# Expert-capacity ranking: reordered row-group pairs, one more group on the Scalar engine, new homes for the comparison buffers, shorter slot chain

A Trainium2 kernel in raw Bass, reviewed for correctness before it was run.

## The reference

~~~python
import numpy as np
import jax
import jax.numpy as jnp
def _softmax(x, axis=-1):
    return jax.nn.softmax(x, axis=axis)
def _gelu(x):
    return jax.nn.gelu(x, approximate=True)
def _silu(x):
    return jax.nn.silu(x)
def _sigmoid(x):
    return jax.nn.sigmoid(x)
def _layernorm(x, axis=-1, eps=1e-05):
    m = jnp.mean(x, axis=axis, keepdims=True)
    v = jnp.var(x, axis=axis, keepdims=True)
    return (x - m) / jnp.sqrt(v + eps)
def _scatter_add(tgt, idx, src, axis=0):
    return tgt.at[idx].add(src)
def _segment_sum(src, seg, n):
    return jax.ops.segment_sum(src, seg, n)
kernel_name = 'mk_vit_tower_d1_tok_img768_r4_cad461'
def setup_inputs(seed: int=0):
    np.random.seed(seed)
    _w = jnp.asarray
    def _rec_inputs():
        import jax
        import jax.numpy as jnp
        _rk = jax.random.key(seed)
        x = -0.00016672 + 0.999947 * jax.random.normal(jax.random.fold_in(_rk, 1), (64, 3, 96, 96), jnp.float32)
        return x
    x = _rec_inputs()
    def _L0_tok_setup():
        import jax, jax.numpy as jnp
        import numpy as np
        B, C, H, W = (64, 3, 96, 96)
        P = 16
        NH, NW = (H // P, W // P)
        N = NH * NW
        PATCH_DIM = C * P * P
        DIM = 192
        def _layernorm(x, g, b, eps=1e-05):
            mu = jnp.mean(x, axis=-1, keepdims=True)
            var = jnp.var(x, axis=-1, keepdims=True)
            return (x - mu) * jax.lax.rsqrt(var + eps) * g + b
        key = jax.random.key(seed)
        ks = jax.random.split(key, 8)
        img = jax.random.normal(ks[0], (B, C, H, W), dtype=jnp.float32)
        ln1_g = jnp.ones((PATCH_DIM,), jnp.float32)
        ln1_b = jnp.zeros((PATCH_DIM,), jnp.float32)
        W_lin = jax.random.normal(ks[1], (PATCH_DIM, DIM), jnp.float32) / np.sqrt(PATCH_DIM)
        b_lin = jnp.zeros((DIM,), jnp.float32)
        ln2_g = jnp.ones((DIM,), jnp.float32)
        ln2_b = jnp.zeros((DIM,), jnp.float32)
        pos_embedding = jax.random.normal(ks[2], (1, N + 1, DIM), jnp.float32)
        cls_token = jax.random.normal(ks[3], (1, 1, DIM), jnp.float32)
        return {'img': img, 'ln1_g': ln1_g, 'ln1_b': ln1_b, 'W_lin': W_lin, 'b_lin': b_lin, 'ln2_g': ln2_g, 'ln2_b': ln2_b, 'pos_embedding': pos_embedding, 'cls_token': cls_token}
    _L0_tok_all = _L0_tok_setup()
    _L0_tok_in = {k: v for k, v in _L0_tok_all.items() if k in ('ln1_g', 'ln1_b', 'W_lin', 'b_lin', 'ln2_g', 'ln2_b', 'pos_embedding', 'cls_token')}
    del _L0_tok_all
    def _L0_attn_setup():
        import jax, jax.numpy as jnp
        import numpy as np
        B, T, D = (2, 512, 192)
        H, K, V = (8, 64, 96)
        F = 32
        def positional_features(positions, feature_size, seq_length):
            nb = feature_size // 2
            pow_rate = np.exp(np.log(seq_length + 1) / nb).astype(np.float32)
            center_widths = pow_rate ** jnp.arange(1, nb + 1, dtype=jnp.float32) - 1.0
            emb = (center_widths[None, :] > jnp.abs(positions)[:, None]).astype(jnp.float32)
            return jnp.concatenate([emb, jnp.sign(positions)[:, None] * emb], axis=-1)
        def relative_shift(x):
            b, h, t1, t2 = x.shape
            x = jnp.pad(x, ((0, 0), (0, 0), (0, 0), (1, 0)))
            x = x.reshape(b, h, t2 + 1, t1)[:, :, 1:, :].reshape(b, h, t1, t2)
            return x[..., :(t2 + 1) // 2]
        key = jax.random.key(seed)
        ks = jax.random.split(key, 9)
        w = lambda k, shape: jax.random.normal(k, shape, jnp.float32) * 0.02
        return {'x': jax.random.normal(ks[0], (B, T, D), jnp.float32), 'Wq': w(ks[1], (D, H * K)), 'Wk': w(ks[2], (D, H * K)), 'Wv': w(ks[3], (D, H * V)), 'Wrk': w(ks[4], (F, H * K)), 'r_w_bias': w(ks[5], (H, K)), 'r_r_bias': w(ks[6], (H, K)), 'Wo': w(ks[7], (H * V, D)), 'bo': jnp.zeros((D,), jnp.float32)}
    _L0_attn_all = _L0_attn_setup()
    _L0_attn_in = {k: v for k, v in _L0_attn_all.items() if k in ('Wq', 'Wk', 'Wv', 'Wrk', 'r_w_bias', 'r_r_bias', 'Wo', 'bo')}
    del _L0_attn_all
    def _L0_ffn_setup():
        import jax, jax.numpy as jnp
        import numpy as np
        DIM = 192
        NUM_EXPERTS = 8
        TOP_K = 2
        MLP_RATIO = 4
        CAPACITY_RATIO = 1.25
        key = jax.random.key(seed)
        ks = jax.random.split(key, 6)
        B, N, C = (16, 256, DIM)
        H = MLP_RATIO * C
        s_in = 1.0 / np.sqrt(C)
        s_h = 1.0 / np.sqrt(H)
        return {'x': jax.random.normal(ks[0], (B, N, C), dtype=jnp.float32), 'Wg': jax.random.normal(ks[1], (C, NUM_EXPERTS), dtype=jnp.float32) * s_in, 'W1': jax.random.normal(ks[2], (NUM_EXPERTS, C, H), dtype=jnp.float32) * s_in, 'b1': jnp.zeros((NUM_EXPERTS, H), dtype=jnp.float32), 'W2': jax.random.normal(ks[3], (NUM_EXPERTS, H, C), dtype=jnp.float32) * s_h, 'b2': jnp.zeros((NUM_EXPERTS, C), dtype=jnp.float32)}
    _L0_ffn_all = _L0_ffn_setup()
    _L0_ffn_in = {k: v for k, v in _L0_ffn_all.items() if k in ('Wg', 'W1', 'b1', 'W2', 'b2')}
    del _L0_ffn_all
    return {'x': x, 'L0_tok_ln1_g': _L0_tok_in['ln1_g'], 'L0_tok_ln1_b': _L0_tok_in['ln1_b'], 'L0_tok_W_lin': _L0_tok_in['W_lin'], 'L0_tok_b_lin': _L0_tok_in['b_lin'], 'L0_tok_ln2_g': _L0_tok_in['ln2_g'], 'L0_tok_ln2_b': _L0_tok_in['ln2_b'], 'L0_tok_pos_embedding': _L0_tok_in['pos_embedding'], 'L0_tok_cls_token': _L0_tok_in['cls_token'], 'L0_attn_Wq': _L0_attn_in['Wq'], 'L0_attn_Wk': _L0_attn_in['Wk'], 'L0_attn_Wv': _L0_attn_in['Wv'], 'L0_attn_Wrk': _L0_attn_in['Wrk'], 'L0_attn_r_w_bias': _L0_attn_in['r_w_bias'], 'L0_attn_r_r_bias': _L0_attn_in['r_r_bias'], 'L0_attn_Wo': _L0_attn_in['Wo'], 'L0_attn_bo': _L0_attn_in['bo'], 'L0_ffn_Wg': _L0_ffn_in['Wg'], 'L0_ffn_W1': _L0_ffn_in['W1'], 'L0_ffn_b1': _L0_ffn_in['b1'], 'L0_ffn_W2': _L0_ffn_in['W2'], 'L0_ffn_b2': _L0_ffn_in['b2']}
def reference(x, L0_tok_ln1_g, L0_tok_ln1_b, L0_tok_W_lin, L0_tok_b_lin, L0_tok_ln2_g, L0_tok_ln2_b, L0_tok_pos_embedding, L0_tok_cls_token, L0_attn_Wq, L0_attn_Wk, L0_attn_Wv, L0_attn_Wrk, L0_attn_r_w_bias, L0_attn_r_r_bias, L0_attn_Wo, L0_attn_bo, L0_ffn_Wg, L0_ffn_W1, L0_ffn_b1, L0_ffn_W2, L0_ffn_b2):
    import jax
    import jax.numpy as jnp
    def _L0_tok_ref(img, ln1_g, ln1_b, W_lin, b_lin, ln2_g, ln2_b, pos_embedding, cls_token):
        import jax, jax.numpy as jnp
        import numpy as np
        B, C, H, W = (64, 3, 96, 96)
        P = 16
        NH, NW = (H // P, W // P)
        N = NH * NW
        PATCH_DIM = C * P * P
        DIM = 192
        def _layernorm(x, g, b, eps=1e-05):
            mu = jnp.mean(x, axis=-1, keepdims=True)
            var = jnp.var(x, axis=-1, keepdims=True)
            return (x - mu) * jax.lax.rsqrt(var + eps) * g + b
        b = img.shape[0]
        x = img.reshape(b, C, NH, P, NW, P)
        x = jnp.transpose(x, (0, 2, 4, 3, 5, 1))
        x = x.reshape(b, N, PATCH_DIM)
        x = _layernorm(x, ln1_g, ln1_b)
        x = jnp.einsum('bnp,pd->bnd', x, W_lin) + b_lin
        x = _layernorm(x, ln2_g, ln2_b)
        cls = jnp.broadcast_to(cls_token, (b, 1, DIM))
        x = jnp.concatenate([cls, x], axis=1)
        x = x + pos_embedding[:, :N + 1]
        return x
    def _L0_attn_ref(x, Wq, Wk, Wv, Wrk, r_w_bias, r_r_bias, Wo, bo):
        import jax, jax.numpy as jnp
        import numpy as np
        B, T, D = (2, 512, 192)
        H, K, V = (8, 64, 96)
        F = 32
        def positional_features(positions, feature_size, seq_length):
            nb = feature_size // 2
            pow_rate = np.exp(np.log(seq_length + 1) / nb).astype(np.float32)
            center_widths = pow_rate ** jnp.arange(1, nb + 1, dtype=jnp.float32) - 1.0
            emb = (center_widths[None, :] > jnp.abs(positions)[:, None]).astype(jnp.float32)
            return jnp.concatenate([emb, jnp.sign(positions)[:, None] * emb], axis=-1)
        def relative_shift(x):
            b, h, t1, t2 = x.shape
            x = jnp.pad(x, ((0, 0), (0, 0), (0, 0), (1, 0)))
            x = x.reshape(b, h, t2 + 1, t1)[:, :, 1:, :].reshape(b, h, t1, t2)
            return x[..., :(t2 + 1) // 2]
        b, t, _ = x.shape
        q = (x @ Wq).reshape(b, t, H, K).transpose(0, 2, 1, 3) * K ** (-0.5)
        k = (x @ Wk).reshape(b, t, H, K).transpose(0, 2, 1, 3)
        v = (x @ Wv).reshape(b, t, H, V).transpose(0, 2, 1, 3)
        content = jnp.einsum('bhtk,bhsk->bhts', q + r_w_bias[None, :, None, :], k)
        positions = jnp.arange(-t + 1, t, dtype=jnp.float32)
        pos_emb = positional_features(positions, F, t)
        r_k = (pos_emb @ Wrk).reshape(2 * t - 1, H, K)
        rel = jnp.einsum('bhtk,rhk->bhtr', q + r_r_bias[None, :, None, :], r_k)
        rel = relative_shift(rel)
        attn = jax.nn.softmax(content + rel, axis=-1)
        out = jnp.einsum('bhts,bhsv->bhtv', attn, v)
        out = out.transpose(0, 2, 1, 3).reshape(b, t, H * V)
        return out @ Wo + bo
    def _L0_ffn_ref(x, Wg, W1, b1, W2, b2):
        import jax, jax.numpy as jnp
        import numpy as np
        DIM = 192
        NUM_EXPERTS = 8
        TOP_K = 2
        MLP_RATIO = 4
        CAPACITY_RATIO = 1.25
        B, N, C = x.shape
        E = W1.shape[0]
        K = TOP_K
        T = B * N
        cap = int(CAPACITY_RATIO * T * K / E)
        xf = x.reshape(T, C)
        logits = xf @ Wg
        topv, topi = jax.lax.top_k(logits, K)
        w = jax.nn.softmax(topv, axis=-1)
        priority = w[:, 0]
        order = jnp.argsort(-priority)
        e_ids = topi[order].reshape(T * K)
        w_ord = w[order].reshape(T * K)
        tok_rep = jnp.repeat(order, K)
        oh = jax.nn.one_hot(e_ids, E, dtype=jnp.int32)
        pos = (jnp.cumsum(oh, axis=0) * oh).sum(-1) - 1
        keep = pos < cap
        slot = jnp.where(keep, e_ids * cap + pos, E * cap)
        buf = jnp.zeros((E * cap + 1, C), xf.dtype).at[slot].set(xf[tok_rep])
        buf_e = buf[:E * cap].reshape(E, cap, C)
        h = jax.nn.gelu(jnp.einsum('ecd,edh->ech', buf_e, W1) + b1[:, None, :], approximate=False)
        out = jnp.einsum('ech,ehd->ecd', h, W2) + b2[:, None, :]
        out_flat = jnp.concatenate([out.reshape(E * cap, C), jnp.zeros((1, C), xf.dtype)], axis=0)
        y_assign = out_flat[slot] * (w_ord * keep.astype(xf.dtype))[:, None]
        y = jnp.zeros((T, C), xf.dtype).at[tok_rep].add(y_assign)
        return y.reshape(B, N, C)
    h = _L0_tok_ref(x, L0_tok_ln1_g, L0_tok_ln1_b, L0_tok_W_lin, L0_tok_b_lin, L0_tok_ln2_g, L0_tok_ln2_b, L0_tok_pos_embedding, L0_tok_cls_token)
    h = h + _L0_attn_ref(_layernorm(h, axis=-1), L0_attn_Wq, L0_attn_Wk, L0_attn_Wv, L0_attn_Wrk, L0_attn_r_w_bias, L0_attn_r_r_bias, L0_attn_Wo, L0_attn_bo)
    h = h + _L0_ffn_ref(_layernorm(h, axis=-1), L0_ffn_Wg, L0_ffn_W1, L0_ffn_b1, L0_ffn_W2, L0_ffn_b2)
    return h
_drawn_inputs = setup_inputs
def setup_inputs(seed=0):
    import zlib
    import numpy as np
    out = dict(_drawn_inputs(seed))
    spreads = {'L0_tok_ln1_g': (1.0, 0.2),
     'L0_tok_ln1_b': (0.0, 0.1),
     'L0_tok_b_lin': (0.0, 0.1),
     'L0_tok_ln2_g': (1.0, 0.2),
     'L0_tok_ln2_b': (0.0, 0.1),
     'L0_attn_bo': (0.0, 0.1),
     'L0_ffn_b1': (0.0, 0.1),
     'L0_ffn_b2': (0.0, 0.1)}
    factors = {'L0_attn_Wq': 6.086,
     'L0_attn_Wk': 4.636,
     'L0_attn_Wrk': 8.0,
     'L0_attn_r_w_bias': 7.579,
     'L0_attn_r_r_bias': 8.0}
    for name, (base, spread) in spreads.items():
        noise = np.random.default_rng([zlib.crc32(name.encode()), seed]).standard_normal(out[name].shape)
        drawn = base * np.exp(spread * noise) if base else spread * noise
        out[name] = jnp.asarray(drawn.astype(out[name].dtype))
    for name, factor in factors.items():
        out[name] = (out[name] * factor).astype(out[name].dtype)
    return out
~~~

## The kernel before

This version passed the check below.

Parts that the change does not touch are left out, as marked.

~~~python
from contextlib import ExitStack
import numpy as np
import concourse.bass as bass
from concourse import mybir
F32 = mybir.dt.float32
BF16 = mybir.dt.bfloat16
I32 = mybir.dt.int32
ALU = mybir.AluOpType
ACT = mybir.ActivationFunctionType
AX = mybir.AxisListType
B, C, IMG, PATCH = 64, 3, 96, 16
NH = IMG // PATCH
D = 192
T = NH * NH + 1
H, K, V, F = 8, 64, 96, 32
R = 2 * T - 1
E, HID = 8, 4 * D
CAP = int(1.25 * B * T * 2 / E)
EPS = 1e-5
IPG = 3
G = IPG * T
NG = -(-B // IPG)
STEPS = NG // 2
ROWS = NG * G
LAST = B * T - (NG - 1) * G
G2 = 2 * G
KD = D // 2
HB = H // 2
WIDE = 640
SKEW = WIDE - 1
REL_IMG = T * SKEW
SPLIT = 96
PD = C * PATCH * PATCH
PC = PD // 128
XF = NH * PD
ZR = 8
TAIL = 4
XW = D + TAIL
NT = -(-CAP // 128)
HALF = CAP // 2
HC = HID // 128
N_EARLY, N_CONST, N_AW = 5, 18, 10
UNITS = NH * NH // 2
N_FILL = 2 + -(-(2 * ROWS // ZR) // 128) + (2 * ROWS % ZR > 0)
RT = 7
HALF_ULP = 2.0 ** -25
BIG = 1.0e6
assert NG % 2 == 0 and 36 * WIDE + H * R <= REL_IMG
def head_at(j):
    return j % HB * 2 + j // HB
def is_step(s, n):
    return isinstance(s, int) and s == n
def tile_rows(i):
    return min(128, CAP - 128 * i)
def build(nc, x, ln1_g, ln1_b, W_lin, b_lin, ln2_g, ln2_b, pos_embedding, cls_token,
          Wq, Wk, Wv, Wrk, r_w_bias, r_r_bias, Wo, bo, Wg, W1, b1, W2, b2,
          c_ident, c_block, c_ind, c_pos, c_iota, c_upper, c_real, c_tok, c_blank, out):
    h_dram = nc.dram_tensor("h_tokens", [ROWS, D], F32).ap()
    rel_dram = nc.dram_tensor("rel_scores", [NG * IPG * REL_IMG + WIDE], F32).ap()
    xbuf = nc.dram_tensor("routed_rows", [E * CAP, XW], F32).ap()
    ybuf = nc.dram_tensor("expert_out", [2 * ROWS, D], F32).ap()
    with ExitStack() as ctx:
        def sb(name, shape, dt=F32):
            return ctx.enter_context(nc.sbuf_tensor(name, shape, dt))
        def sem(name):
            return ctx.enter_context(nc.semaphore(name))
        PS = ctx.enter_context(nc.psum_tensor("PS", [128, 8, 512], F32))
# ... lines 68 to 87 left out
        clsP = sb("clsP", [64, D])
        wq = sb("wq", [KD, 2, H * K])
        wk = sb("wk", [KD, 2, H * K])
        wv = sb("wv", [KD, 2, H * V])
        wrk = sb("wrk", [F, H * K])
        rk = sb("rk", [128, HB, R])
# ... lines 94 to 96 left out
        boB = sb("boB", [G, D])
        wg = sb("wg", [KD, 2, E])
        def carve(memory):
            at = [0]
            def piece(parts, n, dt=F32):
                words = n if dt is F32 else n // 2
                a, at[0] = at[0], at[0] + words
                assert at[0] <= memory.shape[1]
                v = memory[0:parts, a:a + words]
                return v if dt is F32 else v.bitcast(dt)
            return piece
        wide = sb("wide", [128, (NH // 2) * XF])
        xv = wide[:, :].rearrange("p (j w f) -> p j w f", j=NH // 2, w=NH)
        piece = carve(wide)
        xT = piece(KD, 2 * G2).rearrange("p (k n) -> p k n", k=2)
        qw = piece(128, HB * G2).rearrange("p (m n) -> p m n", m=HB)
        qr = piece(128, HB * G2).rearrange("p (m n) -> p m n", m=HB)
        kT = piece(128, HB * G2).rearrange("p (m n) -> p m n", m=HB)
        v_sb = piece(G, 2 * H * V).rearrange("p (g n) -> p g n", g=2)
        rel = piece(G, 2 * H * R).rearrange("p (g n) -> p g n", g=2)
        relw = piece(G, 2 * H * T).rearrange("p (g n) -> p g n", g=2)
        sc = piece(G, 2 * H * T).rearrange("p (g n) -> p g n", g=2)
        pb = piece(G, 2 * H * G).rearrange("p (g n) -> p g n", g=2)
        pT = piece(G, 2 * H * G).rearrange("p (g n) -> p g n", g=2)
        o_sb = piece(G, 2 * H * V).rearrange("p (g n) -> p g n", g=2)
        oT = piece(128, 2 * HC * G).rearrange("p (g n) -> p g n", g=2)
        piece = carve(wide)
        hT = [piece(128, HC * CAP).rearrange("p (c n) -> p c n", c=HC) for _ in range(2)]
        piece = carve(wide)
        prow = piece(G, ROWS)
        before = piece(G, 2 * ROWS, BF16).rearrange("p (a i n) -> p a i n", a=2, i=NG)
        sgn = piece(G, RT * ROWS, BF16).rearrange("p (j i n) -> p j i n", j=RT, i=NG)
        piece = carve(wide)
        ycat = piece(G, 8 * D).rearrange("p (a b c d) -> p a b c d", a=2, b=2, c=2)
        res = piece(G, 4 * D).rearrange("p (a c d) -> p a c d", a=2, c=2)
        narrow = sb("narrow", [128, 60 * D])
        piece = carve(narrow)
        W_raw = piece(128, PC * D).rearrange("p (c d) -> p c d", c=PC)
        W_cen = piece(128, PC * D).rearrange("p (c d) -> p c d", c=PC)
        posB = piece(128, NH * NH // 2 * D).rearrange("p (j n) -> p j n", j=NH // 2)
        xTt = piece(128, 2 * 6 * 128).rearrange("p (a c n) -> p a c n", a=2, c=6)
        zt = piece(128, UNITS * D).rearrange("p (j w d) -> p j w d", j=NH // 2, w=NH)
        piece = carve(narrow)
        xe = piece(128, 2 * NT * XW).rearrange("p (a n w) -> p a n w", a=2, n=NT)
        xeT = piece(KD, 2 * CAP).rearrange("p (k n) -> p k n", k=2)
        w1s = piece(KD, 4 * HID).rearrange("p (a k n) -> p a k n", a=2, k=2)
        w2s = piece(128, 2 * HC * D).rearrange("p (a c d) -> p a c d", a=2, c=HC)
        ye_memory = piece(128, 2 * NT * D)
        ye = ye_memory.rearrange("p (a n d) -> p a n d", a=2, n=NT)
        piece = carve(ye_memory)
        own = piece(G, ROWS, BF16).rearrange("p (j n) -> p j n", j=NG)
        bn1 = sb("bn1", [128, NH // 2, NH, 2, 6])
        mv1 = sb("mv1", [128, NH // 2, NH, 2])
        ve1 = sb("ve1", [128, NH // 2, NH])
        rs1 = sb("rs1", [128, NH // 2, NH])
        bnt = sb("bnt", [128, NH // 2, NH, 6])
        mvt = sb("mvt", [128, NH // 2, NH, 2])
        vet = sb("vet", [128, NH // 2, NH])
        rst = sb("rst", [128, NH // 2, NH])
        nhalf = sb("nhalf", [128, NH])
        h_all = sb("h_all", [G, NG + 2, D])
        xr_all = sb("xr_all", [G, NG, XW])
        xn = sb("xn", [G, 2, D])
        xn2 = sb("xn2", [G, 2, D])
        xnT = sb("xnT", [KD, 2, G2])
        st = sb("st", [G, 6])
        mv = sb("mv", [G, 2, 2])
        ve = sb("ve", [G, 2])
        rs = sb("rs", [G, 2])
        st2 = sb("st2", [G, 6])
        mv2 = sb("mv2", [G, 2, 2])
        ve2 = sb("ve2", [G, 2])
# ... lines 169 to 180 left out
        l2 = sb("l2", [G, NG, E])
        ex = sb("ex", [G, NG])
        w01 = sb("w01", [G, 2, NG])
        prio = sb("prio", [G, NG])
        prio_up = sb("prio_up", [G, NG])
        prio_dn = sb("prio_dn", [G, NG])
        nudged = sb("nudged", [G, NG, G])
        lower_by = sb("lower_by", [G, G])
        ohh = sb("ohh", [G, NG, E], BF16)
        ohn = sb("ohn", [G, NG, E], BF16)
        ohs = sb("ohs", [G, E])
        ohsb = sb("ohsb", [G, E], BF16)
        onesb = sb("onesb", [G, G], BF16)
        base = sb("base", [G, 2, NG])
        tmp4 = sb("tmp4", [G, 2, 2, E])
        posk = sb("posk", [G, 2, NG])
        keep = sb("keep", [G, 2, NG])
        slot = sb("slot", [G, 2, NG])
        sloti = sb("sloti", [G, 2, NG], I32)
        b1s = sb("b1s", [128, 2, HC])
        b2s = sb("b2s", [128, 2, D])
        wb2 = sb("wb2", [128, 2, NT, D])
        first = sb("first", [128, 2, NT])
        wsel = sb("wsel", [128, 2, NT])
        wtmp = sb("wtmp", [128, 2, NT])
        dst = sb("dst", [128, 2, NT])
        dsti = sb("dsti", [128, 2, NT], I32)
        s_const = sem("const_loaded")
        s_early = sem("tok_weights_loaded")
        s_x = [[sem(f"x_loaded{j}_{f}") for f in range(2)] for j in range(NH // 2)]
        s_aw = sem("attn_weights_loaded")
        s_set = sem("memsets_done")
        s_setv = sem("dve_consts_done")
        s_gw = sem("gw_done")
        s_mean = sem("colmean_psum")
        s_rkp = sem("rk_psum")
        s_wc = sem("w_centred")
        s_rk = sem("rk_ready")
        s_xrc = [sem(f"routed_rows_copied{g}") for g in range(2)]
        s_cls = sem("cls_ready")
        s_tT = sem("tok_transposed")
        s_tTa = sem("tok_evac_act")
        s_tz = sem("tok_product")
# ... lines 224 to 305 left out
        def _(sp):
# ... lines 307 to 349 left out
            sp.dma_start(xbuf[0:n0].rearrange("(p n) w -> p n w", p=128),
                         bc(blank[:, :].rearrange("p (a w) -> p a w", a=1), [128, n0 // 128, XW])).then_inc(s_fill, 16)
            sp.dma_start(xbuf[n0:E * CAP], blank[0:E * CAP - n0, :]).then_inc(s_fill, 16)
            nz = 2 * ROWS // ZR
            for a in range(0, nz, 128):
# ... lines 355 to 357 left out
            if 2 * ROWS % ZR:
                sp.dma_start(ybuf[nz * ZR:2 * ROWS], zeros[0:2 * ROWS % ZR, 0:D]).then_inc(s_fill, 16)
            hv = h_dram[0:B * T, :].rearrange("(b t) d -> b t d", t=T)
            for j in range(NH // 2):
# ... lines 362 to 366 left out
                if j == 0:
                    sp.wait_ge(s_cls, 1)
                    sp.dma_start(hv[:, 0, :], clsP[:, :]).then_inc(s_ho[0], 16)
                    sp.dma_start(h_dram[B * T:ROWS, :], zeros[0:ROWS - B * T, 0:D]).then_inc(s_ho[0], 16)
            for j in range(NH // 2):
                sp.wait_ge(s_ho[j], 64 if j == 0 else 32)
            hg = h_dram.rearrange("(g p) d -> p g d", p=G)
            for a, b_ in ((0, 2), (2, NG)):
                sp.dma_start(h_all[0:SPLIT, a:b_], hg[0:SPLIT, a:b_]).then_inc(s_h, 16)
                sp.dma_start(h_all[SPLIT:G, a:b_], hg[SPLIT:G, a:b_]).then_inc(s_h, 16)
                sp.wait_ge(s_h, 32 if a == 0 else 64)
            def rows_of(start, n, pitch):
                return rel_dram[bass.ds(start, n * pitch)].rearrange("(p w) -> p w", w=pitch)[:, 0:H * R]
# ... lines 380 to 404 left out
            def load_rows(e, p):
# ... lines 406 to 409 left out
                sp.dma_start(xe[0:CAP - full * 128, p, full],
                             xbuf[bass.ds(e * CAP + full * 128, CAP - full * 128)]).then_inc(s_ex[p], 16)
            for p in range(2):
                load_weights(p, p)
# ... lines 414 to 417 left out
            with sp.Fori(1, E // 2) as i:
                for p in range(2):
                    e = i * 2 + p
                    sp.wait_ge(s_ye, NT * (e - 1))
                    load_weights(e, p)
                    load_rows(e, p)
            yv = ybuf.rearrange("(k g p) d -> p k g d", k=2, p=G)
            for p in range(2):
                sp.wait_ge(s_ys[p], 16 * NT * (E // 2))
            def load_y(s, p):
                for k in range(2):
# ... lines 429 to 453 left out
        def _(pe):
# ... lines 455 to 565 left out
            def scores(s, first):
                for g in range(2):
# ... lines 568 to 573 left out
                    else:
                        if g == 0:
                            pe.wait_ge(s_re[1], 1)
                        else:
                            pe.wait_ge(s_k, 2)
                    for n in range(2):
# ... lines 580 to 596 left out
            def gate_rows(s, n):
                pe.wait_ge(s_v[1], n)
                for g in range(2):
                    pe.wait_ge(s_xr[g], s + 1)
                    for k in range(2):
                        last = pe.transpose(PS[0:KD, 2, k * G2 + g * G:k * G2 + (g + 1) * G],
                                            xn2[:, g, k * KD:(k + 1) * KD], ident[0:G, 0:G])
                last.then_inc(s_xrp, 1)
            def gate(s):
                pe.wait_ge(s_xrT, s + 1)
                for g in range(2):
                    for k in range(2):
                        last = pe.matmul(PS[0:G, 3, g * E:(g + 1) * E], xnT[:, k, g * G:(g + 1) * G], wg[:, k, :],
                                         start=(g == 0 and k == 0), stop=(k == 1), skip_group_check=True)
                last.then_inc(s_lp, 1)
            def fronts(s):
                return STEPS if isinstance(s, int) and s == STEPS - 1 else s + 2
            rows_transposed(0, True)
            front(0, True)
            scores(0, True)
            rows_transposed(1, False)
            def step(s):
                front(s, False)
                back(s - 1)
                scores(s, False)
                gate_rows(s - 1, s + 1)
                rows_transposed(s + 1, False)
                gate(s - 1)
            step(1)
            with pe.Fori(2, STEPS) as s:
                step(s)
            back(STEPS - 1)
            gate_rows(STEPS - 1, STEPS)
            gate(STEPS - 1)
            pe.wait_ge(s_prio, 1)
            for g in range(NG):
                last = pe.transpose(PS[0:G, g // 4, (g % 4) * G:(g % 4 + 1) * G],
                                    bc(prio[:, g:g + 1], [G, G]), ident[0:G, 0:G])
                if g % 4 == 3 or g == NG - 1:
                    last.then_inc(s_pbp, 1)
            for j in range(NG):
                at = PS[0:G, 6 + j // 2 % 2, j % 2 * E:(j % 2 + 1) * E]
                if j < NG - RT:
                    pe.wait_ge(s_bef, j + 1)
                if j == 0:
                    pe.wait_ge(s_own, 1)
                if j % 2 == 0 and j >= 4:
                    pe.wait_ge(s_slot, j // 2 - 1)
                if j == NG - RT:
                    pe.wait_ge(s_sgn, 1)
                for i in range(NG):
                    if i == j or j < NG - RT:
                        lhsT = own[:, j, :] if i == j else before[:, j % 2, i, :]
                        last = pe.matmul(at, lhsT, ohb[:, i, :],
                                         start=(j % 2 == 0 and i == 0), stop=True, skip_group_check=True)
                    else:
                        last = pe.matmul(at, sgn[:, j - (NG - RT), i, :], ohh[:, i, :],
                                         start=(j % 2 == 0 and i == 0), stop=True, skip_group_check=True)
                if j >= NG - RT:
                    pe.matmul(at, onesb[:, :], ohsb[:, :], start=False, stop=True, skip_group_check=True)
                    last = pe.matmul(at, onesb[:, :], ohn[:, j, :], start=False, stop=True, skip_group_check=True)
                last.then_inc(s_cnt, 1)
            def expert(i2, p, first):
                e = i2 * 2 + p
                pe.wait_ge(s_ex[p], i2 * 32 + 32)
                for k in range(2):
                    for i in range(NT):
                        n = tile_rows(i)
                        last = pe.transpose(PS[0:KD, 2 * k + i // 4, 128 * (i % 4):128 * (i % 4) + n],
                                            xe[0:n, p, i, k * KD:(k + 1) * KD], ident[0:n, 0:n])
                last.then_inc(s_xep, 1)
                pe.wait_ge(s_ew[p], i2 * 64 + 64)
                pe.wait_ge(s_xea, e + 1)
                pe.wait_ge(s_xed, e + 1)
                per = 2 * HC
                for c in range(HC):
                    for n in range(2):
                        u = 2 * c + n
                        bank = 4 + u % 4
                        if u >= 4:
                            pe.wait_ge(s_hg, e * per + u - 3)
                        elif u < 2 and not first:
                            pe.wait_ge(s_ye, e * NT - 1 + u)
                        for k in range(2):
                            last = pe.matmul(PS[:, bank, 0:HALF], w1s[:, p, k, c * 128:(c + 1) * 128],
                                             xeT[:, k, n * HALF:(n + 1) * HALF], start=(k == 0), stop=(k == 1))
                        last.then_inc(s_hp, 1)
                for i in range(NT):
                    bank = 4 + i % 4
                    n = tile_rows(i)
                    if i >= 4:
                        pe.wait_ge(s_ye, e * NT + i - 3)
                    else:
                        pe.wait_ge(s_hg, e * per + per)
                    for c in range(HC):
# ... lines 692 to 700 left out
        def _(act):
# ... lines 702 to 707 left out
            def rows_transposed(s):
                act.wait_ge(s_xTp, s + 1)
                nc.scalar.copy(xT[:, :, :].rearrange("p k n -> p (k n)"), PS[0:KD, 0, 0:2 * G2]).then_inc(s_xT, 1)
            def front(s, first):
                for m2 in range(2):
# ... lines 713 to 741 left out
            def gate(s):
                act.wait_ge(s_xrp, s + 1)
                nc.scalar.copy(xnT[:, :, :].rearrange("p k n -> p (k n)"), PS[0:KD, 2, 0:2 * G2]).then_inc(s_xrT, 1)
            act.wait_ge(s_aw, 16 * N_AW)
            rows_transposed(0)
# ... lines 747 to 764 left out
            for b_ in range(3, -(-NG // 4)):
                act.wait_ge(s_pbp, b_ + 1)
                n = min(4, NG - 4 * b_) * G
                last = nc.scalar.copy(prow[:, b_ * 4 * G:b_ * 4 * G + n], PS[0:G, b_, 0:n])
# ... lines 769 to 794 left out
        def _(dve):
# ... lines 796 to 814 left out
            def ln1_end(j):
# ... lines 816 to 818 left out
                ch(last)
                v.tensor_scalar(ve1[:, j, :], mv1[:, j, :, 1], EPS, None, ALU.add).then_inc(s_v1, 1)
            for w in range(NH // 2):
                ln1_stats(0, w)
# ... lines 823 to 830 left out
            def ln2_stats(j):
# ... lines 832 to 837 left out
                ch(last)
                v.tensor_scalar(vet[:, j, :], mvt[:, j, :, 1], EPS, None, ALU.add).then_inc(s_v2, 1)
            def ln2_rows(j):
                dve.wait_ge(s_r2, j + 1)
# ... lines 842 to 845 left out
            for j in range(NH // 2):
                dve.wait_ge(s_r1, j + 1)
                for w in range(NH):
                    u = j * NH + w
                    dve.wait_ge(s_tz, u + 1)
                    v.scalar_tensor_tensor(zt[:, j, w, :], PS[:, 4 + u % 4, 0:D], rs1[:, j, w:w + 1], cB[:, :],
                                           ALU.mult, ALU.add).then_inc(s_tze, 1)
                    if j + 1 < NH // 2:
                        ln1_stats(j + 1, w)
# ... lines 855 to 863 left out
            def ln1(s):
                for g in range(2):
                    ch(v.bn_stats(st[:, :], h_all[:, 2 * s + g, :]))
                    ch(v.bn_aggr(mv[:, g, :], st[:, :]))
                v.tensor_scalar(ve[:, :], mv[:, :, 1], EPS, None, ALU.add).then_inc(s_va, 1)
                dve.wait_ge(s_ra, s + 1)
                for g in range(2):
# ... lines 871 to 894 left out
            def back(s):
# ... lines 896 to 900 left out
                for g in range(2):
                    dve.wait_ge(s_ptp[g], s + 1)
                    v.tensor_tensor(pT[:, g, :].rearrange("p (h t) -> p h t", h=H), heads(2 + 2 * g, G),
                                    bc(block[:, :].rearrange("p (a t) -> p a t", a=1), [G, H, G]),
                                    ALU.mult).then_inc(s_pt[g], 1)
                for g in range(2):
                    dve.wait_ge(s_op[g], s + 1)
                    v.tensor_tensor(o_sb[:, g, :].rearrange("p (h t) -> p h t", h=H), heads((6, 2)[g], V),
                                    bc(rinv[:, g, :].rearrange("p (h a) -> p h a", a=1), [G, H, V]),
                                    ALU.mult).then_inc(s_o[g], 1)
                dve.wait_ge(s_hb, s + 1)
                for g in range(2):
                    dve.wait_ge(s_wop[g], s + 1)
                    v.tensor_tensor(h_all[:, 2 * s + g, :], h_all[:, 2 * s + g, :], PS[0:G, g, 0:D],
                                    ALU.add).then_inc(s_h1[g], 1)
                    dve.drain()
                    ch(v.bn_stats(st2[:, :], h_all[:, 2 * s + g, :]))
                    ch(v.bn_aggr(mv2[:, g, :], st2[:, :]))
                    v.tensor_scalar(ve2[:, g:g + 1], mv2[:, g, 1:2], EPS, None, ALU.add).then_inc(s_vb[g], 1)
                for g in range(2):
                    dve.wait_ge(s_rb[g], s + 1)
# ... lines 922 to 925 left out
                    v.tensor_scalar(xn2[:, g, :], h_all[:, 2 * s + g, :], mv2[:, g, 0:1], rs2[:, g:g + 1],
                                    ALU.subtract, ALU.mult).then_inc(s_xr[g], 1)
            def logits(s):
                dve.wait_ge(s_lp, s + 1)
# ... lines 930 to 953 left out
            src = logit[:, :, :]
            for k, (m, ii) in enumerate(((m1, i1), (m2, i2))):
                ch(v.tensor_reduce(m[:, :], src, AX.X, ALU.max))
                ch(v.tensor_tensor(tmp8[:, :, :], src, col(m[:, :]), ALU.is_equal))
                ch(v.scalar_tensor_tensor(tmp8[:, :, :], tmp8[:, :, :], -8.0, io8, ALU.mult, ALU.add))
                ch(v.tensor_reduce(ii[:, :], tmp8[:, :, :], AX.X, ALU.min))
                ch(v.tensor_tensor(oh[:, k], io, col(ii[:, :]), ALU.is_equal))
                if k == 0:
                    ch(v.scalar_tensor_tensor(l2[:, :, :], oh[:, 0], -1.0e30, src, ALU.mult, ALU.add))
                    src = l2[:, :, :]
            v.tensor_tensor(ex[:, :], m2[:, :], m1[:, :], ALU.subtract).then_inc(s_d, 1)
            for k in range(2):
                ch(v.tensor_tensor(oh[:, k], oh[:, k], col(real[:, :]), ALU.mult))
            ch(v.tensor_tensor(ohb[:, :, :], oh[:, 0], oh[:, 1], ALU.add))
            dve.wait_ge(s_e, 1)
            ch(v.tensor_scalar(w01[:, 0, :], ex[:, :], 1.0, None, ALU.add))
            ch(v.reciprocal(w01[:, 0, :], w01[:, 0, :]))
            ch(v.tensor_tensor(w01[:, 1, :], w01[:, 0, :], ex[:, :], ALU.mult))
            v.tensor_scalar(prio[:, :], w01[:, 0, :], -0.75, -0.25, ALU.add, ALU.max).then_inc(s_prio, 1)
            dve.wait_ge(s_prio, 1)
            v.tensor_scalar(prio_up[:, :], prio[:, :], HALF_ULP, None, ALU.add)
            v.tensor_scalar(prio_dn[:, :], prio[:, :], -HALF_ULP, None, ALU.add).then_inc(s_nudge, 1)
            v.tensor_copy(xr_all[:, :, D], w01[:, 0, :])
            v.tensor_copy(xr_all[:, :, D + 1], w01[:, 1, :])
            v.tensor_copy(xr_all[:, :, D + 2], i1[:, :])
            v.tensor_copy(xr_all[:, :, D + 3], tok[:, :])
            for k, ii in enumerate((i1, i2)):
                v.tensor_scalar(base[:, k, :], ii[:, :], float(CAP), BIG, ALU.mult, ALU.add)
            v.tensor_scalar(lower_by[:, :], upper[:, :], HALF_ULP, None, ALU.mult)
            v.tensor_scalar(ohh[:, :, :], ohb[:, :, :], 0.5, None, ALU.mult)
            v.tensor_scalar(ohn[:, :, :], ohb[:, :, :], -0.5, None, ALU.mult)
            ch(v.tensor_reduce(ohs[:, :], ohb[:, :, :].rearrange("p g e -> p e g"), AX.X, ALU.add))
            v.tensor_scalar(ohsb[:, :], ohs[:, :], 0.5, None, ALU.mult)
            for b_ in range(3):
                dve.wait_ge(s_pbp, b_ + 1)
                last = v.tensor_copy(prow[:, b_ * 4 * G:(b_ + 1) * 4 * G], PS[0:G, b_, 0:4 * G])
            last.then_inc(s_pb, 1)
            dve.wait_ge(s_pb, 1)
            def compare(j):
                pj = prow[:, j * G:(j + 1) * G]
                if j >= 2:
                    dve.wait_ge(s_cnt, j - 1)
                for a, b_, op in ((0, j, ALU.is_le), (j + 1, NG, ALU.is_lt)):
                    if b_ > a:
                        last = v.tensor_tensor(before[:, j % 2, a:b_, :],
                                               bc(pj.rearrange("p (a n) -> p a n", a=1), [G, b_ - a, G]),
                                               bc(prio[:, a:b_].rearrange("p (i a) -> p i a", a=1),
                                                  [G, b_ - a, G]), op)
                last.then_inc(s_bef, 1)
            def compare_own():
                dve.wait_ge(s_pba, 1)
                p3 = prow[:, :].rearrange("p (j n) -> p j n", j=NG)
                l3 = bc(lower_by[:, :].rearrange("p (a n) -> p a n", a=1), [G, NG, G])
                ch(v.tensor_tensor(nudged[:, :, :], p3, l3, ALU.subtract))
                v.tensor_tensor(own[:, :, :], nudged[:, :, :], bc(prio[:, :].rearrange("p (j a) -> p j a", a=1), [G, NG, G]),
                                ALU.is_lt).then_inc(s_own, 1)
            def slots(q):
                dve.wait_ge(s_cnt, 2 * q + 2)
                w2 = slice(2 * q, 2 * q + 2)
                ranks = PS[0:G, 6 + q % 2, 0:2 * E].rearrange("p (a g e) -> p a g e", a=1, g=2)
                ch(v.tensor_tensor(tmp4[:, :, :, :], oh[:, :, w2, :], bc(ranks, [G, 2, 2, E]), ALU.mult))
                ch(v.tensor_reduce(posk[:, :, w2], tmp4[:, :, :, :], AX.X, ALU.add))
                ch(v.scalar_tensor_tensor(keep[:, :, w2], posk[:, :, w2], float(CAP),
                                          bc(real[:, w2].rearrange("p (a g) -> p a g", a=1), [G, 2, 2]),
                                          ALU.is_lt, ALU.mult))
                ch(v.tensor_tensor(slot[:, :, w2], base[:, :, w2], posk[:, :, w2], ALU.add))
                ch(v.scalar_tensor_tensor(slot[:, :, w2], keep[:, :, w2], -BIG, slot[:, :, w2], ALU.mult, ALU.add))
                v.tensor_copy(sloti[:, :, w2], slot[:, :, w2]).then_inc(s_slot, 1)
            compare(0)
            compare_own()
            for j in range(1, NG):
                if j < NG - RT:
                    compare(j)
                if j >= 2 and j % 2 == 0:
                    slots(j // 2 - 1)
            slots(NG // 2 - 1)
            def expert(e, p, i):
                dve.wait_ge(s_xep, e + 1)
                for k in range(2):
                    last = v.tensor_copy(xeT[:, k, 0:512], PS[0:KD, 2 * k, 0:512])
                last.then_inc(s_xed, 1)
                t = lambda n: xe[:, p, :, D + n]
                ch(v.tensor_scalar(first[:, p, :], t(2), eidx[:, bass.ds(e, 1)], None, ALU.is_equal))
                ch(v.tensor_tensor(wtmp[:, p, :], first[:, p, :], t(0), ALU.mult))
                ch(v.tensor_scalar(first[:, p, :], first[:, p, :], -1.0, 1.0, ALU.mult, ALU.add))
                ch(v.tensor_tensor(wsel[:, p, :], first[:, p, :], t(1), ALU.mult))
                v.tensor_tensor(wsel[:, p, :], wsel[:, p, :], wtmp[:, p, :], ALU.add).then_inc(s_wsel, 1)
                ch(v.scalar_tensor_tensor(dst[:, p, :], first[:, p, :], float(ROWS), t(3), ALU.mult, ALU.add))
                dve.wait_ge(s_ys[p], i * (16 * NT)) if not isinstance(i, int) or i else None
                v.tensor_copy(dsti[:, p, :], dst[:, p, :]).then_inc(s_di, 1)
                dve.wait_ge(s_wb, e + 1)
                for n in range(NT):
                    dve.wait_ge(s_yp, e * NT + n + 1)
                    r = tile_rows(n)
                    v.scalar_tensor_tensor(ye[0:r, p, n, :], PS[0:r, 4 + n % 4, 0:D], wsel[0:r, p, n:n + 1],
                                           wb2[0:r, p, n, :], ALU.mult, ALU.add).then_inc(s_ye, 1)
            for p in range(2):
                expert(p, p, 0)
# ... lines 1052 to 1054 left out
            def total(s, p, i):
                dve.wait_ge(s_yl[p], i * 64 + 64)
                ch(v.tensor_tensor(ycat[:, p, 0], ycat[:, p, 0], ycat[:, p, 1], ALU.add))
                if not isinstance(i, int) or i:
                    dve.wait_ge(s_out[p], i * 64)
                v.tensor_tensor(res[:, p], ycat[:, p, 0], h_all[:, bass.ds(2 * s, 2), :], ALU.add).then_inc(s_sum, 1)
            for p in range(2):
                total(p, p, 0)
# ... lines 1063 to 1067 left out
        def _(pool):
            p_ = nc.gpsimd
            def rsqrt(o, i):
                return p_.tensor_tensor(o, i, nhalf[0:i.shape[0], 0:i.shape[1]], ALU.pow)
            pool.wait_ge(s_setv, 1)
            pool.wait_ge(s_v1, 1)
            rsqrt(rs1[:, 0, :], ve1[:, 0, :]).then_inc(s_r1, 1)
            pool.wait_ge(s_const, 16 * N_CONST)
            p_.tensor_tensor(clsP[:, :], clsB[:, 0, :], clsB[:, 1, :], ALU.add).then_inc(s_cls, 1)
            rows = lambda b_: bc(b_[:, :].rearrange("p (a d) -> p a d", a=1), [128, NH, D])
            for j in range(NH // 2):
                pv = posB[:, j, :].rearrange("p (w d) -> p w d", w=NH)
                p_.tensor_tensor(pv, pv, rows(b2B), ALU.add).then_inc(s_pos, 1)
            for j in range(NH // 2):
                if j + 1 < NH // 2:
                    pool.wait_ge(s_v1, j + 2)
                    rsqrt(rs1[:, j + 1, :], ve1[:, j + 1, :]).then_inc(s_r1, 1)
                pool.wait_ge(s_v2, j + 1)
                rsqrt(rst[:, j, :], vet[:, j, :]).then_inc(s_r2, 1)
                pool.wait_ge(s_tn, j + 1)
                pool.wait_ge(s_pos, j + 1)
                p_.tensor_tensor(zt[:, j], zt[:, j], rows(g2B), ALU.mult)
                pool.drain()
                p_.tensor_tensor(zt[:, j], zt[:, j], posB[:, j, :].rearrange("p (w d) -> p w d", w=NH),
                                 ALU.add).then_inc(s_ht, 1)
            pool.wait_ge(s_aw, 16 * N_AW)
            def ln1(s):
                pool.wait_ge(s_va, s + 1)
                rsqrt(rs[:, :], ve[:, :]).then_inc(s_ra, 1)
            def bias(s):
                pool.wait_ge(s_xn, s + 1)
                hs = h_all[:, bass.ds(2 * s, 2), :]
                p_.tensor_tensor(hs, hs, bc(boB[:, :].rearrange("p (a d) -> p a d", a=1), [G, 2, D]),
                                 ALU.add).then_inc(s_hb, 1)
            def ln2(s):
                for g in range(2):
                    pool.wait_ge(s_vb[g], s + 1)
                    rsqrt(rs2[:, g:g + 1], ve2[:, g:g + 1]).then_inc(s_rb[g], 1)
                for g in range(2):
                    pool.wait_ge(s_xr[g], s + 1)
                    p_.tensor_copy(xr_all[:, 2 * s + g, 0:D], xn2[:, g, :]).then_inc(s_xrc[g], 1)
            ln1(0)
            bias(0)
            ln1(1)
            with pool.Fori(1, STEPS) as s:
                ln2(s - 1)
                bias(s)
                ln1(s + 1)
            ln2(STEPS - 1)
            for c in s_xrc:
                pool.wait_ge(c, STEPS)
            p_.memset(xe[:, :, :, :], 0.0).then_inc(s_xe0, 1)
            pool.wait_ge(s_fill, 16 * N_FILL)
            for g in range(NG):
                if g % 2 == 0:
                    pool.wait_ge(s_slot, g // 2 + 1)
                for k in range(2):
                    p_.indirect_dma_start(xbuf, bass.IndirectOffsetOnAxis(ap=sloti[:, k, g:g + 1], axis=0),
                                          xr_all[:, g, :], None, bounds_check=E * CAP - 1,
                                          oob_is_err=False).then_inc(s_sct, 16)
            def expert(e, p):
                pool.wait_ge(s_ew[p], 64 * (e // 2 + 1))
                pool.wait_ge(s_wsel, e + 1)
                if e >= 2:
                    pool.wait_ge(s_ye, NT * (e - 1))
                for n in range(NT):
                    last = p_.tensor_scalar(wb2[:, p, n, :], b2s[:, p, :], wsel[:, p, n:n + 1], None, ALU.mult)
                last.then_inc(s_wb, 1)
                pool.wait_ge(s_di, e + 1)
                for n in range(NT):
                    r = tile_rows(n)
                    pool.wait_ge(s_ye, e * NT + n + 1)
                    p_.indirect_dma_start(ybuf, bass.IndirectOffsetOnAxis(ap=dsti[0:r, p, n:n + 1], axis=0),
                                          ye[0:r, p, n, :], None, bounds_check=2 * ROWS - 1,
                                          oob_is_err=False).then_inc(s_ys[p], 16)
            for e in range(E):
                expert(e, e % 2)
_INS = ["x", "L0_tok_ln1_g", "L0_tok_ln1_b", "L0_tok_W_lin", "L0_tok_b_lin", "L0_tok_ln2_g", "L0_tok_ln2_b",
# ... lines 1146 to 1148 left out
def constants():
# ... lines 1150 to 1160 left out
    blank = np.zeros((128, XW), f)
    blank[:, XW - 1] = BIG
    return {
        "c_ident": np.eye(128, dtype=f), "c_block": block, "c_ind": ind, "c_pos": np.ascontiguousarray(pos.T),
# ... lines 1165 to 1168 left out
def kernel(**inputs):
# ... lines 1170 to 1174 left out
    for name, a in feed:
# ... lines 1176 to 1187 left out
        args.append(nc.dram_tensor(name, a.shape, mybir.dt.from_np(a.dtype), kind="ExternalInput").ap())
    args.append(nc.dram_tensor("out", (B * T, D), F32, kind="ExternalOutput").ap())
# ... lines 1190 to 1193 left out
~~~

## The change

The ranking phase counts, for each token, how many tokens of higher priority chose the same expert. The change moves one more row group from VectorE comparisons to the ScalarE sign path (`RT = 8`) and interleaves the two kinds of pairs through `RANKED`, so that TensorE has ScalarE-fed work while VectorE prepares the next comparison. `SLOTS_AFTER` places the first eight slot computations among the comparisons. The comparison buffers move into memory that is idle until the expert phase, and the slot arithmetic writes int32 directly with fewer chained steps.

~~~diff
--- before.py
+++ after.py
@@ -41,9 +41,11 @@
 HC = HID // 128
 N_EARLY, N_CONST, N_AW = 5, 18, 10
 UNITS = NH * NH // 2
 N_FILL = 2 + -(-(2 * ROWS // ZR) // 128) + (2 * ROWS % ZR > 0)
-RT = 7
+RT = 8
+RANKED = [0, 1, 2, 7, 3, 8, 4, 9, 5, 10, 6]
+SLOTS_AFTER = {2: 0, 4: 1, 6: 2, 8: 3, 9: 4, 11: 5, 12: 6, 13: 7}
 HALF_ULP = 2.0 ** -25
 BIG = 1.0e6
 assert NG % 2 == 0 and 36 * WIDE + H * R <= REL_IMG
 def head_at(j):
@@ -123,9 +125,8 @@
         piece = carve(wide)
         hT = [piece(128, HC * CAP).rearrange("p (c n) -> p c n", c=HC) for _ in range(2)]
         piece = carve(wide)
         prow = piece(G, ROWS)
-        before = piece(G, 2 * ROWS, BF16).rearrange("p (a i n) -> p a i n", a=2, i=NG)
         sgn = piece(G, RT * ROWS, BF16).rearrange("p (j i n) -> p j i n", j=RT, i=NG)
         piece = carve(wide)
         ycat = piece(G, 8 * D).rearrange("p (a b c d) -> p a b c d", a=2, b=2, c=2)
         res = piece(G, 4 * D).rearrange("p (a c d) -> p a c d", a=2, c=2)
@@ -137,15 +138,18 @@
         xTt = piece(128, 2 * 6 * 128).rearrange("p (a c n) -> p a c n", a=2, c=6)
         zt = piece(128, UNITS * D).rearrange("p (j w d) -> p j w d", j=NH // 2, w=NH)
         piece = carve(narrow)
         xe = piece(128, 2 * NT * XW).rearrange("p (a n w) -> p a n w", a=2, n=NT)
-        xeT = piece(KD, 2 * CAP).rearrange("p (k n) -> p k n", k=2)
+        xeT_memory = piece(128, 2 * CAP)
+        xeT = xeT_memory[0:KD].rearrange("p (k n) -> p k n", k=2)
         w1s = piece(KD, 4 * HID).rearrange("p (a k n) -> p a k n", a=2, k=2)
         w2s = piece(128, 2 * HC * D).rearrange("p (a c d) -> p a c d", a=2, c=HC)
         ye_memory = piece(128, 2 * NT * D)
         ye = ye_memory.rearrange("p (a n d) -> p a n d", a=2, n=NT)
-        piece = carve(ye_memory)
-        own = piece(G, ROWS, BF16).rearrange("p (j n) -> p j n", j=NG)
+        wb2_memory = sb("wb2", [128, 2 * NT * D])
+        wb2 = wb2_memory[:, :].rearrange("p (a n d) -> p a n d", a=2, n=NT)
+        before = [carve(m)(G, ROWS, BF16).rearrange("p (i n) -> p i n", i=NG) for m in (ye_memory, wb2_memory)]
+        own = carve(xeT_memory)(G, ROWS, BF16).rearrange("p (j n) -> p j n", j=NG)
         bn1 = sb("bn1", [128, NH // 2, NH, 2, 6])
         mv1 = sb("mv1", [128, NH // 2, NH, 2])
         ve1 = sb("ve1", [128, NH // 2, NH])
         rs1 = sb("rs1", [128, NH // 2, NH])
@@ -198,9 +202,8 @@
         slot = sb("slot", [G, 2, NG])
         sloti = sb("sloti", [G, 2, NG], I32)
         b1s = sb("b1s", [128, 2, HC])
         b2s = sb("b2s", [128, 2, D])
-        wb2 = sb("wb2", [128, 2, NT, D])
         first = sb("first", [128, 2, NT])
         wsel = sb("wsel", [128, 2, NT])
         wtmp = sb("wtmp", [128, 2, NT])
         dst = sb("dst", [128, 2, NT])
@@ -633,21 +636,21 @@
                 last = pe.transpose(PS[0:G, g // 4, (g % 4) * G:(g % 4 + 1) * G],
                                     bc(prio[:, g:g + 1], [G, G]), ident[0:G, 0:G])
                 if g % 4 == 3 or g == NG - 1:
                     last.then_inc(s_pbp, 1)
-            for j in range(NG):
-                at = PS[0:G, 6 + j // 2 % 2, j % 2 * E:(j % 2 + 1) * E]
+            for nth, j in enumerate(2 * q + a for q in RANKED for a in range(2)):
+                at = PS[0:G, 6 + nth // 2 % 2, j % 2 * E:(j % 2 + 1) * E]
                 if j < NG - RT:
                     pe.wait_ge(s_bef, j + 1)
-                if j == 0:
+                if nth == 0:
                     pe.wait_ge(s_own, 1)
-                if j % 2 == 0 and j >= 4:
-                    pe.wait_ge(s_slot, j // 2 - 1)
+                if nth % 2 == 0 and nth >= 4:
+                    pe.wait_ge(s_slot, nth // 2 - 1)
                 if j == NG - RT:
                     pe.wait_ge(s_sgn, 1)
                 for i in range(NG):
                     if i == j or j < NG - RT:
-                        lhsT = own[:, j, :] if i == j else before[:, j % 2, i, :]
+                        lhsT = own[:, j, :] if i == j else before[j % 2][:, i, :]
                         last = pe.matmul(at, lhsT, ohb[:, i, :],
                                          start=(j % 2 == 0 and i == 0), stop=True, skip_group_check=True)
                     else:
                         last = pe.matmul(at, sgn[:, j - (NG - RT), i, :], ohh[:, i, :],
@@ -991,12 +994,12 @@
             dve.wait_ge(s_pb, 1)
             def compare(j):
                 pj = prow[:, j * G:(j + 1) * G]
                 if j >= 2:
-                    dve.wait_ge(s_cnt, j - 1)
+                    dve.wait_ge(s_cnt, 2 * RANKED.index(j // 2 - 1) + j % 2 + 1)
                 for a, b_, op in ((0, j, ALU.is_le), (j + 1, NG, ALU.is_lt)):
                     if b_ > a:
-                        last = v.tensor_tensor(before[:, j % 2, a:b_, :],
+                        last = v.tensor_tensor(before[j % 2][:, a:b_, :],
                                                bc(pj.rearrange("p (a n) -> p a n", a=1), [G, b_ - a, G]),
                                                bc(prio[:, a:b_].rearrange("p (i a) -> p i a", a=1),
                                                   [G, b_ - a, G]), op)
                 last.then_inc(s_bef, 1)
@@ -1006,28 +1009,29 @@
                 l3 = bc(lower_by[:, :].rearrange("p (a n) -> p a n", a=1), [G, NG, G])
                 ch(v.tensor_tensor(nudged[:, :, :], p3, l3, ALU.subtract))
                 v.tensor_tensor(own[:, :, :], nudged[:, :, :], bc(prio[:, :].rearrange("p (j a) -> p j a", a=1), [G, NG, G]),
                                 ALU.is_lt).then_inc(s_own, 1)
-            def slots(q):
-                dve.wait_ge(s_cnt, 2 * q + 2)
+            def slots(nth):
+                dve.wait_ge(s_cnt, 2 * nth + 2)
+                q = RANKED[nth]
                 w2 = slice(2 * q, 2 * q + 2)
-                ranks = PS[0:G, 6 + q % 2, 0:2 * E].rearrange("p (a g e) -> p a g e", a=1, g=2)
+                ranks = PS[0:G, 6 + nth % 2, 0:2 * E].rearrange("p (a g e) -> p a g e", a=1, g=2)
                 ch(v.tensor_tensor(tmp4[:, :, :, :], oh[:, :, w2, :], bc(ranks, [G, 2, 2, E]), ALU.mult))
                 ch(v.tensor_reduce(posk[:, :, w2], tmp4[:, :, :, :], AX.X, ALU.add))
-                ch(v.scalar_tensor_tensor(keep[:, :, w2], posk[:, :, w2], float(CAP),
+                v.scalar_tensor_tensor(keep[:, :, w2], posk[:, :, w2], float(CAP),
                                           bc(real[:, w2].rearrange("p (a g) -> p a g", a=1), [G, 2, 2]),
-                                          ALU.is_lt, ALU.mult))
+                                          ALU.is_lt, ALU.mult)
                 ch(v.tensor_tensor(slot[:, :, w2], base[:, :, w2], posk[:, :, w2], ALU.add))
-                ch(v.scalar_tensor_tensor(slot[:, :, w2], keep[:, :, w2], -BIG, slot[:, :, w2], ALU.mult, ALU.add))
-                v.tensor_copy(sloti[:, :, w2], slot[:, :, w2]).then_inc(s_slot, 1)
+                v.scalar_tensor_tensor(sloti[:, :, w2], keep[:, :, w2], -BIG, slot[:, :, w2], ALU.mult,
+                                       ALU.add).then_inc(s_slot, 1)
             compare(0)
             compare_own()
-            for j in range(1, NG):
-                if j < NG - RT:
-                    compare(j)
-                if j >= 2 and j % 2 == 0:
-                    slots(j // 2 - 1)
-            slots(NG // 2 - 1)
+            for j in range(1, NG - RT):
+                compare(j)
+                if j in SLOTS_AFTER:
+                    slots(SLOTS_AFTER[j])
+            for nth in range(len(SLOTS_AFTER), NG // 2):
+                slots(nth)
             def expert(e, p, i):
                 dve.wait_ge(s_xep, e + 1)
                 for k in range(2):
                     last = v.tensor_copy(xeT[:, k, 0:512], PS[0:KD, 2 * k, 0:512])
@@ -1117,11 +1121,11 @@
             for c in s_xrc:
                 pool.wait_ge(c, STEPS)
             p_.memset(xe[:, :, :, :], 0.0).then_inc(s_xe0, 1)
             pool.wait_ge(s_fill, 16 * N_FILL)
-            for g in range(NG):
-                if g % 2 == 0:
-                    pool.wait_ge(s_slot, g // 2 + 1)
+            for nth, g in enumerate(2 * q + a for q in RANKED for a in range(2)):
+                if nth % 2 == 0:
+                    pool.wait_ge(s_slot, nth // 2 + 1)
                 for k in range(2):
                     p_.indirect_dma_start(xbuf, bass.IndirectOffsetOnAxis(ap=sloti[:, k, g:g + 1], axis=0),
                                           xr_all[:, g, :], None, bounds_check=E * CAP - 1,
                                           oob_is_err=False).then_inc(s_sct, 16)
~~~

## The check

The check is the build for the chip, then a run in the instruction-level simulator with its race detector on. The run must end, and the outputs must be finite and agree with the reference within bounds. The ways it can end:

A. it passes
B. a data race: two accesses to the same memory (SBUF, PSUM or DRAM) that nothing orders, a PSUM bank conflict among them
C. a semaphore race: a wait that different increments can meet, or an increment or clear that is not ordered with a wait and can change what the wait sees
D. deadlock or hang: instructions wait on each other for ever, whether the build finds the cycle, the simulator stops, or the run times out
E. NaN or inf turns up in an output or on the way
F. wrong values: finite, but they differ from the reference by more than the check allows
G. a read of memory that was never written or still holds another tile's data, or an access out of bounds
H. the build refuses the kernel: no space, an operand or instruction that the hardware rules do not allow, or a check of the builder such as low-precision accumulation
I. the chip stops the program with an error

## The review, before the run

Sizes: NG = 22, G = 111, ROWS = 2442, CAP = 740, NT = 6, NG − RT = 14. TensorE now takes j in the order 0,1 | 2,3 | 4,5 | 14,15 | 6,7 | 16,17 | 8,9 | 18,19 | 10,11 | 20,21 | 12,13. `RANKED` is a permutation of 0..10.

**Semaphore order between TensorE and VectorE (least trusted).** Each j adds one to `s_cnt`; each `slots` call adds one to `s_slot`.
- At the start of pair k ≥ 2, TensorE waits for `s_slot` ≥ k − 1, through `pe.wait_ge(s_slot, nth // 2 - 1)`.
- VectorE's `compare(j)` waits until the reader of the same buffer, j − 2, is done: `2 * RANKED.index(j // 2 - 1) + j % 2 + 1`.

Trace of VectorE:
- c2 needs cnt 1, then slots(0). c4 needs cnt 3, then slots(1). c6 needs cnt 5, then slots(2). All are reachable.
- c8 needs cnt 9, which is j=6 in pair 4. Pair 3 needs slot ≥ 2 and pair 4 needs slot ≥ 3; `s_slot` is 3. Reachable. slots(3) makes it 4.
- c9 needs cnt 10; slots(4) makes `s_slot` 5.
- c10 needs cnt 13, which is j=8 in pair 6. Pair 5 needs slot ≥ 4 and pair 6 needs slot ≥ 5. Reachable.
- c11 needs cnt 14; slots(5) makes `s_slot` 6.
- c12: `RANKED.index(5)` is 8, so it needs cnt 17, which is j=10, the first of pair 8 (nth = 16). Pair 7 passes with slot ≥ 6 and takes cnt to 16. Pair 8 then waits for `s_slot` ≥ 7.

The seventh increment comes from slots(6). The table entry `12: 6` runs it only after `compare(12)` returns. VectorE waits for cnt 17 with `s_slot` at 6; TensorE waits for `s_slot` 7 with cnt at 16.

No other engine raises either semaphore. Pool only waits on `s_slot` and stops at its seventh pair; ScalarE has no part in it. The cycle is closed. slots(6) needs only cnt 14, so it had to run before `compare(12)`.

**Buffer moves, checked in case something fails earlier.**
- `before[0]` takes 1221 words of `ye_memory` (2304), over old `zt`. The `zt` stores end before `h_all` is loaded (`s_ho`, `s_h`). Safe.
- `before[1]` lies in `wb2_memory`. Pool writes `wb2` only after `s_wsel`, which follows `s_xep` from TensorE after all ranking matmuls. Safe.
- `own` takes 1221 of 1480 words of `xeT_memory`, now 128 partitions, over old `posB`. `xeT` is rewritten only after `s_xep`. Safe.
- `prow` plus `sgn` is 2442 + 9768 = 12210 of 13824 words. ScalarE writes `sgn` over attention buffers only after `s_pbp`, behind every attention matmul. Safe.
- Each `before` buffer is rewritten only after the matmuls of j − 2. Safe.

**PSUM.** Banks 6 and 7 alternate by pair. Bank reuse waits for the slots two pairs back, and `start` falls on the even j of each pair. The skill's PSUM page says such a start clears the bits of the whole bank; the odd j then overwrites its own clear columns. Safe.

**Inputs of the sign path.** j = 14 is the first such group met, so the single `s_sgn` wait covers the rest. `prow` columns from j = 12 come from ScalarE's own copies; VectorE's c12 and c13 come after `s_pba`. `ohh`, `ohn` and `ohsb` are written before the `s_pb` wait. Safe. The ScalarE loop itself is not shown; it is assumed to follow `RT`.

**Slot chain.** `keep` loses its chain step, but the chained `slot` add follows it on the same in-order engine. The int32 output holds exact integers below 2^24. Fine.

**Pool.** Its scatter order follows `RANKED` and its counts match one increment per pair.

Chances: A 2%, B 2%, C 1%, D 92%, E 0.5%, F 1%, G 0.5%, H 1%, I 0%.
Forecast: D.

## The result

The version deadlocked.

~~~text
DeadlockException: Deadlock detected!
simulate(): machine quiescent with 45 timeline(s) still parked — deadlock:
  core 0 I-1682: parked on DeviceAcquire { device: Engine { engine: PE, component: WAIT_STAGE }, role: OTHER, parts: DeviceParts { mask: 65535, mode: 0 } }
  core 0 I-1682: parked on SemWait { wait: SyncWait { sync_type: semaphore, id: 205, ant_name: Some("slots_ready"), wait_mode: sem_ge_imm, wait_value: Some(7), wait_reg: None }, receive_overhead_ns: 29 }
  core 0 I-1683: parked on DeviceAcquire { device: Engine { engine: PE, component: WAIT_STAGE }, role: OTHER, parts: DeviceParts { mask: 65535, mode: 0 } }
  core 0 I-1684: parked on DeviceAcquire { device: Engine { engine: PE, component: WAIT_STAGE }, role: OTHER, parts: DeviceParts { mask: 65535, mode: 0 } }
  core 0 I-1685: parked on DeviceAcquire { device: Engine { engine: PE, component: WAIT_STAGE }, role: OTHER, parts: DeviceParts { mask: 65535, mode: 0 } }
  core 0 I-1686: parked on DeviceAcquire { device: Engine { engine: PE, component: WAIT_STAGE }, role: OTHER, parts: DeviceParts { mask: 65535, mode: 0 } }
  core 0 I-1687: parked on DeviceAcquire { device: Engine { engine: PE, component: WAIT_STAGE }, role: OTHER, parts: DeviceParts { mask: 65535, mode: 0 } }
  core 0 I-1688: parked on DeviceAcquire { device: Engine { engine: PE, component: WAIT_STAGE }, role: OTHER, parts: DeviceParts { mask: 65535, mode: 0 } }
  core 0 I-1689: parked on DeviceAcquire { device: Engine { engine: PE, component: WAIT_STAGE }, role: OTHER, parts: DeviceParts { mask: 65535, mode: 0 } }
  core 0 I-1699: parked on Devi
~~~

## The repair

A later version passed the same check. Against the failing version:

~~~diff
--- before.py
+++ after.py
@@ -38,19 +38,19 @@
 XW = D + TAIL
 NT = -(-CAP // 128)
 HALF = CAP // 2
 HC = HID // 128
 N_EARLY, N_CONST, N_AW = 5, 18, 10
 UNITS = NH * NH // 2
 N_FILL = 2 + -(-(2 * ROWS // ZR) // 128) + (2 * ROWS % ZR > 0)
 RT = 8
 RANKED = [0, 1, 2, 7, 3, 8, 4, 9, 5, 10, 6]
-SLOTS_AFTER = {2: 0, 4: 1, 6: 2, 8: 3, 9: 4, 11: 5, 12: 6, 13: 7}
+SLOTS_AFTER = {2: 0, 4: 1, 6: 2, 8: 3, 9: 4, 10: 5, 11: 6, 12: 7, 13: 8}
 HALF_ULP = 2.0 ** -25
 BIG = 1.0e6
 assert NG % 2 == 0 and 36 * WIDE + H * R <= REL_IMG
 def head_at(j):
     return j % HB * 2 + j // HB
 def is_step(s, n):
     return isinstance(s, int) and s == n
 def tile_rows(i):
     return min(128, CAP - 128 * i)
~~~

## Why

The fault lies between the table `SLOTS_AFTER` and two waits that the change re-indexed. TensorE now takes row groups in pairs in the order `RANKED = [0, 1, 2, 7, 3, 8, 4, 9, 5, 10, 6]`. Each group adds one to `s_cnt`, and each `slots` call on VectorE adds one to `s_slot`.

TensorE reuses PSUM banks 6 and 7 pair by pair, so it waits at the start of pair k (k ≥ 2) with `pe.wait_ge(s_slot, nth // 2 - 1)`, that is, for k − 1 `slots` calls. VectorE rewrites a comparison buffer only after its last reader, with `dve.wait_ge(s_cnt, 2 * RANKED.index(j // 2 - 1) + j % 2 + 1)`. Together they give one rule. If group j − 2 lies in pair k ≥ 2, then k − 1 `slots` calls must stand before `compare(j)` in VectorE's order.

| compare | pair k of its buffer's reader | `s_cnt` awaited | `slots` calls needed before | calls before, failing table |
|---|---|---|---|---|
| 8 | 4 | 9 | 3 | 3 |
| 10 | 6 | 13 | 5 | 5 |
| 11 | 6 | 14 | 5 | 5 |
| 12 | 8 | 17 | 7 | 6 |

VectorE's code order near the end is `compare(11)`, `slots(5)`, `compare(12)`, `slots(6)`, because the entry `12: 6` runs after the comparison with that number. When VectorE reaches `compare(12)`, `s_slot` is 6, and it waits for `s_cnt` 17.

TensorE's code order there is pair 7 (groups 18 and 19), then pair 8, which begins with group 10 at `nth` = 16. Pair 7 needs `s_slot` 6, so it completes and `s_cnt` becomes 16. Before the matmuls of group 10 stands the wait for `s_slot` ≥ 16 // 2 − 1 = 7.

So TensorE, at its wait before group 10, waits for `slots(6)`, which stands behind `compare(12)` on VectorE. VectorE, at its wait inside `compare(12)`, waits for group 10, which stands behind TensorE's wait. The printed lines that raise `s_slot` are all in `slots`, and Pool only waits on it.

The message agrees. An instruction on engine PE is parked on the semaphore `slots_ready` with `wait_value: Some(7)`, and 16 // 2 − 1 is the one value of that TensorE expression that equals 7. The line that names the semaphore is left out, so that `slots_ready` is `s_slot` is inferred from engine, name and value. The printed message ends before any VectorE line; that half rests on the count above.

The repair changes one line. `10: 5, 11: 6` puts `slots(5)` after `compare(10)` and `slots(6)` after `compare(11)`. `slots(6)` needs `s_cnt` 14, which `compare(11)` has already awaited. `s_slot` is then 7 before `compare(12)`, TensorE enters pair 8, and group 10 raises `s_cnt` to 17. `slots(5)` had to move too, because each key holds one call and the order must stay 5, then 6.

The further entry `12: 7` brings `slots(7)` before `compare(13)`; `13: 8` puts `slots(8)` straight after `compare(13)`, where the tail loop would then have put it anyway. By the same count, `10: 5, 11: 6, 13: 7` would also run through (not run): `compare(13)` needs `s_cnt` 18, which pair 8 delivers once `s_slot` is 7, and the tail loop would do the rest.

This cures the fault and hides nothing: no wait was removed or weakened. The moved buffers, `RT = 8`, the order `RANKED`, the shorter slot chain and Pool's reordered scatter stand unchanged in the version that passed.

## On a chip

The chip would hang as well, because both waits are in the instruction streams and no other printed line raises the two semaphores. This rests on the code and on the Trainium skill's "Debugging Trainium Hangs", which lists unsatisfiable semaphore waits as a cause of kernel-level hangs; nothing was run on a chip.

## The review in hindsight

The review was right in the letter and in the cause. The step that decided it was to carry both counters through every comparison until they met: "VectorE waits for cnt 17 with `s_slot` at 6; TensorE waits for `s_slot` 7 with cnt at 16." The tool's value 7 on PE is the second half of that sentence. It also named the remedy, that `slots(6)` "had to run before `compare(12)`", and the later version does this.

One side reason is thin. For the dropped chain step it says that the add "follows it on the same in-order engine". The Trainium skill's "VectorE: DVE Perf Modes" says that a same-engine read after a write is not made safe by the DRAIN that follows every VectorE op; a semaphore, one intervening VectorE instruction or forced strict ordering each helped in its measurements. Here the `slot` add and the `dve.drain()` of its `ch` stand between the write of `keep` and its read, so the verdict "Fine" holds, and the repaired version passed with that chain unchanged.

## What to carry to other kernels

When work on one engine is put in a new order and another engine's calls are placed by a hand-written table, recount the table against the new order. For each call that waits, find the unit it waits for, read which counter value that unit needs first, and count the calls that raise that counter earlier in the waiter's own code order. If nothing else raises that counter, one missing call closes a cycle, even if every earlier comparison has enough calls before it, as 8, 10 and 11 just did here. The cure here was to move the raising call forward and leave the waits as they are; a moved call's own wait has to be recounted too.
